# A change to a kernel

A Trainium2 kernel in raw Bass. Each change is traced through the code before it is run; then its result is given, and at the end why.

## The inputs

From the reference program:

~~~python
kernel_name = 'mk_gnn_resnorm_d1_gnn_r32_e8a216'
_drawn_inputs = setup_inputs
def setup_inputs(seed: int=0):
    np.random.seed(seed)
    _w = jnp.asarray
    def _rec_inputs():
        import jax
        import jax.numpy as jnp
        _gk = jax.random.key(seed)
        x = -0.0005121 + 1.001 * jax.random.normal(jax.random.fold_in(_gk, 1), (3125, 64), jnp.float32)
        _s = jax.random.randint(jax.random.fold_in(_gk, 2), (25000,), 0, 3125, jnp.int32)
        _d = jax.random.randint(jax.random.fold_in(_gk, 3), (25000,), 0, 3125, jnp.int32)
        _loop = jnp.arange(3125, dtype=jnp.int32)
        src = jnp.concatenate([_s, _d, _loop])
        dst = jnp.concatenate([_d, _s, _loop])
        _o = jnp.argsort(dst, stable=True)
        src = src[_o]
        dst = dst[_o]
        edge_weight1 = jax.random.uniform(jax.random.fold_in(_gk, 12), (53125, 1), jnp.float32, 0.0, 0.999999)
        return (x, src, dst, edge_weight1)
    x, src, dst, edge_weight1 = _rec_inputs()
    def _L0_gnn_setup():
        import jax, jax.numpy as jnp
        import numpy as np
        N_NODES = 50000
        N_EDGES = 25000
        NODE_NF = 64
        HIDDEN_NF = 128
        def _linear_params(key, fan_in, fan_out):
            kw, kb = jax.random.split(key)
            bound = 1.0 / np.sqrt(fan_in)
            W = jax.random.uniform(kw, (fan_in, fan_out), minval=-bound, maxval=bound, dtype=jnp.float32)
            b = jax.random.uniform(kb, (fan_out,), minval=-bound, maxval=bound, dtype=jnp.float32)
            return (W, b)
        key = jax.random.key(seed)
        ks = jax.random.split(key, 8)
        h = jax.random.normal(ks[0], (N_NODES, NODE_NF), dtype=jnp.float32)
        row = jax.random.randint(ks[1], (N_EDGES,), 0, N_NODES)
        col = jax.random.randint(ks[2], (N_EDGES,), 0, N_NODES)
        dist = jax.random.uniform(ks[3], (N_EDGES, 1), dtype=jnp.float32)
        eW1, eb1 = _linear_params(ks[4], 2 * NODE_NF + 1, HIDDEN_NF)
        eW2, eb2 = _linear_params(ks[5], HIDDEN_NF, HIDDEN_NF)
        nW1, nb1 = _linear_params(ks[6], HIDDEN_NF + NODE_NF, HIDDEN_NF)
        nW2, nb2 = _linear_params(ks[7], HIDDEN_NF, NODE_NF)
        return {'h': h, 'row': row, 'col': col, 'dist': dist, 'eW1': eW1, 'eb1': eb1, 'eW2': eW2, 'eb2': eb2, 'nW1': nW1, 'nb1': nb1, 'nW2': nW2, 'nb2': nb2}
    _L0_gnn_all = _L0_gnn_setup()
    _L0_gnn_in = {k: v for k, v in _L0_gnn_all.items() if k in ('eW1', 'eb1', 'eW2', 'eb2', 'nW1', 'nb1', 'nW2', 'nb2')}
    del _L0_gnn_all
    return {'x': x, 'src': src, 'dst': dst, 'edge_weight1': edge_weight1, 'L0_gnn_eW1': _L0_gnn_in['eW1'], 'L0_gnn_eb1': _L0_gnn_in['eb1'], 'L0_gnn_eW2': _L0_gnn_in['eW2'], 'L0_gnn_eb2': _L0_gnn_in['eb2'], 'L0_gnn_nW1': _L0_gnn_in['nW1'], 'L0_gnn_nb1': _L0_gnn_in['nb1'], 'L0_gnn_nW2': _L0_gnn_in['nW2'], 'L0_gnn_nb2': _L0_gnn_in['nb2']}
def setup_inputs(seed=0):
    import zlib
    import numpy as np
    out = dict(_drawn_inputs(seed))
    spreads = {}
    factors = {'edge_weight1': 39.441, 'L0_gnn_nb1': 4.257}
    for name, (base, spread) in spreads.items():
        noise = np.random.default_rng([zlib.crc32(name.encode()), seed]).standard_normal(out[name].shape)
        drawn = base * np.exp(spread * noise) if base else spread * noise
        out[name] = jnp.asarray(drawn.astype(out[name].dtype))
    for name, factor in factors.items():
        out[name] = (out[name] * factor).astype(out[name].dtype)
    return out
~~~

## The kernel

This version passes the check below. Parts that the changes do not touch are left out, as marked.

~~~python
from contextlib import ExitStack
import concourse.bass as bass
from concourse import mybir
F32 = mybir.dt.float32
BF16 = mybir.dt.bfloat16
I32 = mybir.dt.int32
ALU = mybir.AluOpType
ACT = mybir.ActivationFunctionType
AX = mybir.AxisListType
ENG = mybir.EngineType
NODES, NF, HID = 3125, 64, 128
EDGES = 53125
LO = 125
WIN = NODES // LO
EP = 125
ECOL = EDGES // EP
SLOT = 128
GT = 4
SPLITS = 3
EPS = 1e-5
ROUND = 1.5 * 2.0 ** 23
LOAD = [50, 30, 40, 46, 52, 52, 52, 52, 51]
CHUNKS = len(LOAD)
COL0 = [sum(LOAD[:k]) for k in range(CHUNKS)]
EVEN = [n + n % 2 for n in LOAD]
LEFT = WIN * (SLOT - 1)
def full_tiles(k):
    n = (EP * LOAD[k] + (LEFT if k else 0)) // SLOT
    return n + 1 - n % 2
FULL = [full_tiles(k) for k in range(CHUNKS)]
COLS = [n + WIN for n in FULL]
SURE = [-(-(EP * sum(LOAD[:k + 1]) - LEFT) // SLOT) for k in range(CHUNKS)]
FLUSH = EDGES // SLOT
TILES = FLUSH + WIN
GROUPS = TILES // GT
TABLE = 512
CMAX, NMAX, BATCH = max(COLS), max(EVEN), 6
V = 4
HALF = WIN // 2 + 1
WSPLIT = [(0, HALF), (HALF, WIN)]
RING = 6
AHEAD = 6
HOTS32 = 5
SORTS = 3
ENC = 8192
TAG = 1 << 29
assert sum(LOAD) == ECOL and TILES % GT == 0 and all(n % 2 == 0 for n in LOAD[:-1]) and V * CMAX <= 512
assert all(EP * COL0[k] // SLOT + FULL[k] <= TABLE for k in range(CHUNKS)) and EP * max(LOAD) + SLOT <= 8000
def chunk_of(g):
    for k in range(CHUNKS):
        if GT * (g + 1) <= SURE[k]:
            return k
    return CHUNKS - 1
def laid(k):
    return COLS[k] if k == CHUNKS - 1 else FULL[k]
def batches(k):
    return [(a, min(BATCH, LOAD[k] - a)) for a in range(0, LOAD[k], BATCH)]
MATCH, SCAN, TOTAL, OFFSET, SUM, SLOTS, DEST, WINDOW, SORT, READ, CARRY, CLOSE, ENCODE, NODES_OF, NODE_X, RESIDUAL, LAY = (
    "match", "scan", "total", "offset", "sum", "slots", "dest", "window", "sort", "read", "carry", "close", "encode",
    "nodes_of", "node_x", "residual", "lay")
VECTOR, TENSOR = {}, {}
def at(table, step, *parts):
    table.setdefault(step, []).extend(parts)
def sorts(k, hots, steps):
    for i, (v, t) in enumerate(zip(hots, steps)):
        at(VECTOR, v, (SORT, k, i))
        at(TENSOR, t, (SORT, k, i))
    assert len(hots) == len(steps) == len(batches(k))
def plan():
# ... lines 70 to 81 left out
    at(VECTOR, 6, (WINDOW, 2, 0))
    sorts(2, [5, 6, 6, 7, 7, 8, 8], [6, 6, 7, 7, 8, 8, 8])
    at(TENSOR, 8, (CLOSE, 2, 0))
    at(VECTOR, 7, (NODES_OF, 3, 0))
    at(VECTOR, 9, (READ, 2, 0), (MATCH, 3, 0), (SCAN, 3, 0))
    at(VECTOR, 10, (SCAN, 3, 1), (TOTAL, 3, 0), (ENCODE, 3, 0))
    at(TENSOR, 10, (OFFSET, 3, 0))
    at(VECTOR, 11, (OFFSET, 3, 0), (SUM, 3, 0))
    at(TENSOR, 11, (DEST, 3, 0))
    at(VECTOR, 12, (DEST, 3, 0), (SUM, 3, 1))
    at(TENSOR, 12, (WINDOW, 3, 0))
    at(VECTOR, 13, (WINDOW, 3, 0), (SLOTS, 3, 0), (NODES_OF, 4, 0))
    at(TENSOR, 13, (CARRY, 3, 0))
    sorts(3, [13, 14, 14, 15, 16, 16, 17, 18], [14, 15, 15, 16, 17, 17, 18, 18])
    at(TENSOR, 18, (CLOSE, 3, 0))
    at(VECTOR, 16, (ENCODE, 4, 0))
    at(VECTOR, 19, (READ, 3, 0))
    for k in range(4, CHUNKS):
        r = SURE[k - 1] // GT - 4
        at(VECTOR, r - 17, (MATCH, k, 0))
# ... lines 102 to 112 left out
        sorts(k, range(r - 10, r - 1), range(r - 9, r))
        at(TENSOR, r - 1, (CLOSE, k, 0))
        at(VECTOR, r, (READ, k, 0))
    for n in range(6):
        at(TENSOR, 84 + 2 * n, (NODE_X, n, 0))
    for i in range(4):
        at(VECTOR, 85 + 2 * i, (RESIDUAL, 0, i))
# ... lines 120 to 124 left out
assert all((READ, k, 0) in sum((VECTOR.get(s, []) for s in range(SURE[k - 1] // GT - 3)), []) for k in range(1, CHUNKS))
CODED = {0: (0, COL0[1]), 1: (COL0[1], COL0[2]), 2: (COL0[2], COL0[3]), 3: (COL0[3], COL0[4]), 4: (COL0[4], ECOL)}
CODED_STEP = {5: 2, 11: 3, 17: 4}
BAT0 = [sum(len(batches(j)) for j in range(k)) for k in range(CHUNKS)]
FLUSH_GROUP = FLUSH // GT
TIGHT = FLUSH_GROUP - 4
SPANS = [(max(0, GT * n - FLUSH % GT), GT * n + GT - FLUSH % GT) for n in range(TILES // GT - FLUSH_GROUP)]
assert SPANS[-1][1] == WIN
PAIRS = [(b, min(b + 2, WIN)) for b in range(0, WIN, 2)]
PAIR_SPANS = [(a, min(a + 4, len(PAIRS))) for a in range(0, len(PAIRS), 4)]
PARTS = [(s, b, min(b + 4, WIN)) for s in range(1, SPLITS) for b in range(0, WIN, 4)]
USE_PQ = len(PAIR_SPANS)
USE_PARTS = USE_PQ + len(PAIRS)
USES = USE_PARTS + len(PARTS)
def part_use(s, b1):
    if s == 0:
        return USE_PQ + (b1 + 1) // 2 - 1
    return USE_PARTS + PARTS.index((s, (b1 - 1) // 4 * 4, b1))
OUT_SPANS = [(0, SPANS[1][1])] + SPANS[2:]
OUTS = len(OUT_SPANS)
LAST_SPLIT = [(0, 13), (13, 21), (21, WIN)]
ACT_SQUARES = (0, 1, 3)
ROWS = [(0, 112), (112, LO)]
def build(nc, x, src, dst, edge_weight, eW1, eb1, eW2, eb2, nW1, nb1, nW2, nb2, out):
    with ExitStack() as ctx:
        def sb(name, shape, dt=F32):
            return ctx.enter_context(nc.sbuf_tensor(name, shape, dt))
        def ps(name, shape, dt=F32):
            return ctx.enter_context(nc.psum_tensor(name, shape, dt))
        def sem(name):
            return ctx.enter_context(nc.semaphore(name))
        q_table = nc.dram_tensor("q_table", [NODES, HID], F32).ap()
        slot_table = nc.dram_tensor("slot_table", [1 + SPLITS, TABLE, SLOT], BF16).ap()
# ... lines 158 to 172 left out
        before = sb("before", [128, 128])
        ones = sb("ones", [128, 128])
# ... lines 175 to 182 left out
        n1a_sb = sb("n1a_sb", [HID, HID])
# ... lines 184 to 192 left out
        agg = [sb(f"agg{i}", [HID, NODES]) for i in range(2)]
# ... lines 194 to 203 left out
        in_win = sb("in_win", [EP, WIN * NMAX], BF16)
        count = sb("count", [EP, WIN * NMAX], BF16)
# ... lines 206 to 226 left out
        hT = load_hot_sb[:, 0:4 * GT * LO].rearrange("p (n l) -> p n l", n=4)
        hid_sb = load_hot_sb[:, 4 * GT * LO:6 * GT * LO].rearrange("p (n l) -> p n l", n=2)
# ... lines 229 to 243 left out
        hT_first = sb("hT_first", [HID, LO])
        n2_sum = sb("n2_sum", [HID, 1])
        yc = x_sb[:].rearrange("p (b f) -> p b f", b=WIN)
        square = sb("square", [LO, NF])
        squared = sb("squared", [LO, GT, NF])
        stat = sb("stat", [LO, 4, WIN])
        eps_sb = sb("eps_sb", [LO, 1])
        sort_ps = [ps(f"sort_ps{i}", [128, V, 128]) for i in range(2)]
        flat_ps = [t[:].rearrange("p v c -> p (v c)") for t in sort_ps]
        layT_ps = [t[0:CMAX, 0:256].bitcast(BF16).rearrange("p (v s) -> p v s", v=1 + SPLITS) for t in flat_ps]
        restT_ps = [t[0:V * WIN, 256:320].bitcast(BF16) for t in flat_ps]
        earlier_ps = [t[0:EP, 0:WIN] for t in flat_ps]
        all_ps = [t[0:EP, 32:32 + WIN] for t in flat_ps]
        dest_ps = [t[0:V * WIN, 64:65] for t in flat_ps]
        upto_ps = [t[0:WIN, 66:67] for t in flat_ps]
        window_ps = [t[0:1, 128:256] for t in flat_ps]
        pre_ps = [ps(f"pre_ps{i}", [128, 512]) for i in range(2)]
        e_ps = [ps(f"e_ps{i}", [128, 512]) for i in range(2)]
        seg_ps = [ps(f"seg_ps{i}", [128, 512]) for i in range(2)]
        y_banks = [e_ps[1], seg_ps[1], pre_ps[0], e_ps[0], seg_ps[1], pre_ps[0]]
        hid_banks = [flat_ps[0], flat_ps[1]] * 3 + [pre_ps[1]]
        work_ps = [pre_ps[0], pre_ps[1], e_ps[0], e_ps[1]]
        names = ("src_in src_rest_in dst_in w_landed x_in w1_in b2_in_sem w2_in nodes_in iotas_ready fills_ready zeros_ready "
                 "v_done ident_ready consts_ready agg_clear work_ready work_read wc_in "
                 "b2_ps_ready b2_copied q_stored enc_ready load_ready "
                 "totals_ready offsets_ready dest_ready dests_ready upto_ready window_ready window_read rest_ready restT_ps_ready restT_ready "
                 "to_ready hots_ready sort_mm sorted_ready index_ready sort_read w_split w_parted "
                 "hot_ready layT_ps_ready layT_ready hotT_ready hot32_ready step_ready pre_ready h1_ready e_ready e2_ready seg_ready "
                 "agg_added agg_whole hx_ps_ready hx_ready x_centred hid_ps_ready hid_summed hid_ready y_ready y_read ln_var ln_squares ln_sd ln_done out_stored").split()
        (src_in, src_rest_in, dst_in, w_landed, x_in, w1_in, b2_in_sem, w2_in, nodes_in, iotas_ready, fills_ready, zeros_ready,
         v_done, ident_ready, consts_ready, agg_clear, work_ready, work_read, wc_in,
         b2_ps_ready, b2_copied, q_stored, enc_ready, load_ready,
         totals_ready, offsets_ready, dest_ready, dests_ready, upto_ready, window_ready, window_read, rest_ready, restT_ps_ready, restT_ready,
         to_ready, hots_ready, sort_mm, sorted_ready, index_ready, sort_read, w_split, w_parted,
         hot_ready, layT_ps_ready, layT_ready, hotT_ready, hot32_ready, step_ready, pre_ready, h1_ready, e_ready, e2_ready, seg_ready,
         agg_added, agg_whole, hx_ps_ready, hx_ready, x_centred, hid_ps_ready, hid_summed, hid_ready, y_ready, y_read, ln_var, ln_squares, ln_sd, ln_done, out_stored) = (
            sem(n) for n in names)
        rows_in = [sem(f"rows_in{i}") for i in range(RING)]
        lay_stored = [sem(f"lay_stored{i}") for i in range(2)]
        slots_in = [sem(f"slots_in{i}") for i in range(AHEAD)]
        HOTS = 1 + V
        FILLS = 7
        def first_done(m):
            return (step_ready, m + 1) if m <= TIGHT else (pre_ready, m - TIGHT)
        def second_done(m):
            return (step_ready, m + 3) if m < TIGHT - 1 else (e_ready, m - TIGHT + 2)
        def seg_done(m):
            return (step_ready, m + 5) if m < TIGHT - 3 else (seg_ready, m - TIGHT + 4)
        def seg_bank(m):
            return seg_ps[m % 2 if m < TIGHT else 0]
        def table(t, t0, n, width):
            flat = t[:].rearrange("p t e -> p (t e)")
            at = slice(t0 * width, (t0 + n) * width) if isinstance(t0, int) else bass.ds(t0 * width, n * width)
            return flat[:, at].rearrange("p (t e) -> p t e", e=width)
        def windows_of(t, n):
            b0, b1 = SPANS[n]
            return t[:, 0:(b1 - b0) * LO].rearrange("p (b l) -> p b l", b=b1 - b0)
        block = ctx.enter_context(nc.Block())
        @block.sync
        def _(sp):
            def load_nodes(c0, c1, landed):
                for a, b in ROWS:
                    sp.dma_start(src_i[a:b, c0:c1], src.rearrange("(p t) -> p t", p=EP)[a:b, c0:c1]).then_inc(landed, 16)
            load_nodes(*CODED[0], src_in)
            for a, b in ROWS:
                sp.dma_start(w_in[a:b, :], edge_weight.rearrange("(p t) o -> p (t o)", p=EP)[a:b, :]).then_inc(w_landed, 16)
            for a, b in ROWS:
                sp.dma_start(dst_i[a:b, :], dst.rearrange("(p t) -> p t", p=EP)[a:b, :]).then_inc(dst_in, 16)
            load_nodes(COL0[1], ECOL, src_rest_in)
            sp.dma_start(eb1_sb[:], eb1.rearrange("(f a) -> f a", a=1)).then_inc(w2_in, 16)
            sp.dma_start(bw_in[:, 0, :], eb2.rearrange("(a f) -> a f", a=1)).then_inc(b2_in_sem, 16)
            sp.dma_start(bw_in[:, 1, :], eW1[2 * NF:2 * NF + 1, :]).then_inc(b2_in_sem, 16)
            sp.dma_start(w2_sb[:], eW2).then_inc(w2_in, 16)
            for e in range(2):
                sp.dma_start(n1x_sb[NF * e:NF * e + NF, e, :], nW1[0:NF, :]).then_inc(nodes_in, 16)
            sp.dma_start(n1a_sb[:], nW1[NF:NF + HID, :]).then_inc(nodes_in, 16)
            sp.dma_start(nb1_sb[:], nb1.rearrange("(f a) -> f a", a=1)).then_inc(nodes_in, 16)
            sp.dma_start(n2_sb[:], nW2).then_inc(nodes_in, 16)
            sp.dma_start(nb2_sb[:], nb2.rearrange("(a f) -> a f", a=1).to_broadcast([LO, NF])).then_inc(nodes_in, 16)
            q_rows_out = q_table.rearrange("(p b) f -> p b f", b=WIN)
            for n0, n1 in ((0, 7), (7, len(PAIRS))):
                sp.wait_ge(work_read, USE_PQ + n1)
                b0, b1 = PAIRS[n0][0], PAIRS[n1 - 1][1]
                for a, b in ROWS:
                    sp.dma_start(q_rows_out[a:b, b0:b1, :], q_sb[a:b, b0:b1, :]).then_inc(q_stored, 16)
            sp.wait_ge(b2_copied, SPLITS)
            sp.dma_start(p_table[LO:128].rearrange("p b s f -> p b (s f)"),
                         bw_part[:, 1].rearrange("p s f -> p (s f)").unsqueeze(1).to_broadcast([SPLITS, WIN, SPLITS * HID])) \
                .then_inc(wc_in, 16)
            by_tile = slot_table.rearrange("v t s -> t v s")
            def store_slots(k):
                n = FULL[k]
                sp.wait_ge(layT_ready, k + 1)
                t0 = nc.values_load_multi_w_load_instructions(
                    queue_i[0:1, k:k + 1], engines=(ENG.SP,), min_val=0, max_val=EP * COL0[k] // SLOT,
                    skip_runtime_bounds_check_because="no more full tiles than edges / 128")[1][0] if k else 0
                where = bass.ds(t0, n) if k else slice(0, n)
                sp.dma_start(by_tile[where], layT[0:n]).then_inc(lay_stored[k % 2], 16)
                sp.wait_ge(lay_stored[k % 2], 16 * (k // 2 + 1))
                if k == CHUNKS - 1:
                    sp.dma_start(by_tile[FLUSH:TILES], layT[n:n + WIN]).then_inc(lay_stored[1 - k % 2], 16)
                    sp.wait_ge(lay_stored[1 - k % 2], 16 * ((k - 1) // 2 + 2))
            for g in range(GROUPS):
                if g == 0 or chunk_of(g) != chunk_of(g - 1):
                    store_slots(chunk_of(g))
                if g >= AHEAD:
                    sp.wait_ge(*first_done(g - AHEAD))
                    sp.wait_ge(hotT_ready, g - AHEAD + 1)
                slots = slot_table[:, GT * g:GT * g + GT, :].rearrange("v t s -> v (t s)")
                sp.dma_start(lo_wide[:, g % AHEAD, :], slots[0:1].to_broadcast([128, GT * SLOT])).then_inc(slots_in[g % AHEAD], 16)
                sp.dma_start(hotT[LO:128, g % AHEAD, :], slots[1:1 + SPLITS]).then_inc(slots_in[g % AHEAD], 16)
            for i, (b0, b1) in enumerate(LAST_SPLIT):
                sp.wait_ge(ln_done, i + 1)
                for a, b in ROWS:
                    sp.dma_start(out.rearrange("(p b) f -> p b f", b=WIN)[a:b, b0:b1, :],
                                 yc[a:b, b0:b1, :]).then_inc(out_stored, 16)
            sp.wait_ge(out_stored, 32 * len(LAST_SPLIT))
        @block.scalar
        def _(act):
            A = nc.scalar
# ... lines 364 to 368 left out
            def clear(t):
                A.activation(t[:], ones[:, 0:1].to_broadcast([HID, NODES]), ACT.Copy, scale=0.0).then_inc(agg_clear, 1)
            act.wait_ge(fills_ready, 1)
            clear(agg[0])
            def twice(values):
                return values.unsqueeze(2).to_broadcast([EP, values.shape[1], 2])
            def high(t, a, b):
                return t[:, a:b].bitcast(BF16).rearrange("p (c e) -> p c e", e=2)[:, :, 1]
            def load_twice(v, a, b):
                t = w_in if v == 0 else enc_i[:, v - 1, :]
                A.activation(load[:, a:b, v, :], twice(high(t, a, b)), ACT.Copy).then_inc(load_ready, 1)
            def load_coded(k):
                act.wait_ge(enc_ready, k + 1)
                for v in range(1, V):
                    load_twice(v, *CODED[k])
            def split_weights(k):
                n, c = FULL[k], laid(k)
                bank = sort_ps[k % 2]
                act.wait_ge(sort_read, k + 1)
                if k:
                    act.wait_ge(layT_ps_ready, k)
                A.activation(lay[:, 1, 0:c], bank[:, 0, 0:c], ACT.Copy)
                if k < CHUNKS - 1:
                    A.activation(rest[:], bank[:, :, n:n + WIN], ACT.Copy).then_inc(rest_ready, 1)
                act.wait_ge(w_split, k + 1)
                A.activation(lay[:, 0, 0:c], lo_i[:, 0:c], ACT.Copy)
                A.activation(lay[:, 2:4, 0:c], w_rest[:, 1:3, 0:c], ACT.Copy).then_inc(w_parted, 1)
            def turn_lay(k):
                act.wait_ge(layT_ps_ready, k + 1)
                if k:
                    act.wait_ge(lay_stored[(k - 1) % 2], 16 * ((k - 1) // 2 + 1))
                A.activation(layT[0:laid(k)], layT_ps[k % 2][0:laid(k)], ACT.Copy).then_inc(layT_ready, 1)
            def turn_rest(k):
                act.wait_ge(restT_ps_ready, k)
                A.activation(restT[:], restT_ps[(k - 1) % 2], ACT.Copy).then_inc(restT_ready, 1)
# ... lines 404 to 420 left out
            def copy_part(i):
                s, b0, b1 = PARTS[i]
                act.wait_ge(work_ready, USE_PARTS + i + 1)
                A.activation(p_table[0:LO, b0:b1, s, :],
                             work_ps[(USE_PARTS + i) % 4][0:LO, 0:(b1 - b0) * HID].rearrange("p (b f) -> p b f", b=b1 - b0),
                             ACT.Copy).then_inc(work_read, 1)
# ... lines 427 to 444 left out
            def convert(g):
                act.wait_ge(hot_ready, g + 1)
                if g >= HOTS32:
                    act.wait_ge(*seg_done(g - HOTS32))
                A.activation(hot32[:, g % HOTS32], hot[:, g % 3, :, 0:LO], ACT.Copy).then_inc(hot32_ready, 1)
            def silu1(m):
                act.wait_ge(*first_done(m))
                if m >= 2:
                    act.wait_ge(*second_done(m - 2))
                A.activation(h1[:, m % 2, :], pre_ps[m % 2][:], ACT.Silu, bias=eb1_sb[:, 0:1]).then_inc(h1_ready, 1)
            def silu2(m):
                act.wait_ge(*second_done(m))
                if m >= 2:
                    act.wait_ge(*seg_done(m - 2))
                A.activation(e2[:, m % 2, :], e_ps[m % 2][:], ACT.Silu).then_inc(e2_ready, 1)
            def node_x(n):
                b0, b1 = SPANS[n]
                act.wait_ge(hx_ps_ready, n + 1)
                act.wait_ge(q_stored, 64)
                A.activation(hx[:, b0 * LO:b1 * LO], hid_banks[n][:, 0:(b1 - b0) * LO], ACT.Copy).then_inc(hx_ready, 1)
            def hidden(n):
                b0, b1 = SPANS[n]
                if n == 0:
                    act.wait_ge(nodes_in, 96)
                if n < 6:
                    act.wait_ge(hid_summed, n + 1)
                    before_silu = hid_sb[:, n % 2, :]
                else:
                    act.wait_ge(hid_ps_ready, n + 1)
                    before_silu = hid_banks[n]
                if n >= 5:
                    act.wait_ge(y_ready, n - 4)
                A.activation(hT[:, n % 4, 0:(b1 - b0) * LO] if n else hT_first[:], before_silu[:, 0:(b1 - b0) * LO], ACT.Silu,
                             bias=nb1_sb[:, 0:1]).then_inc(hid_ready, 1)
            def squares(i):
                act.wait_ge(y_read, i + 1)
                for b in range(*OUT_SPANS[i]):
                    summed = sum(OUT_SPANS[j][1] - OUT_SPANS[j][0] for j in ACT_SQUARES if j < i) + b - OUT_SPANS[i][0]
                    act.wait_ge(ln_var, summed)
                    A.activation(square[:], yc[:, b, :], ACT.Square, accum_out=stat[:, 1, b:b + 1]).then_inc(ln_var, 1)
            def deviation(i):
                b0, b1 = LAST_SPLIT[i]
                act.wait_ge(ln_var, sum(OUT_SPANS[j][1] - OUT_SPANS[j][0] for j in ACT_SQUARES if OUT_SPANS[j][1] <= b1))
                act.wait_ge(ln_squares, sum(1 for j in range(OUTS) if j not in ACT_SQUARES and OUT_SPANS[j][1] <= b1))
                A.activation(stat[:, 2, b0:b1], stat[:, 1, b0:b1], ACT.Sqrt, bias=eps_sb[:, 0:1],
                             scale=1.0 / NF).then_inc(ln_sd, 1)
            for m in range(GROUPS):
                if m > TIGHT:
# ... lines 493 to 520 left out
            hidden(4)
            squares(0)
            hidden(5)
            squares(1)
            hidden(6)
            act.wait_ge(fills_ready, FILLS)
            deviation(0)
            squares(3)
            deviation(1)
            deviation(2)
        @block.gpsimd
        def _(pool):
            P = nc.gpsimd
            P.iota(part_i[:], pattern=[[0, 1]], base=0, channel_multiplier=1).then_inc(iotas_ready, 1)
            P.iota(iota_i[:], pattern=[[1, 512]], base=0, channel_multiplier=0).then_inc(iotas_ready, 1)
            P.iota(dest_i[:], pattern=[[128, V], [1, WIN]], base=0, channel_multiplier=0).then_inc(iotas_ready, 1)
            fills = [(ones[:], 1.0), (ones3[:], 1.0), (run_prev[:], 0.0), (carried[:], 0.0), (win_b[:, ECOL:ECOL + 1], -1.0),
                     (queue_f[:], 0.0), (eps_sb[:], EPS)]
            zeros = [(w1_sb[NF:2 * NF, :, 0, :], 0.0), (w1_sb[0:NF, :, 1, :], 0.0), (xT[NF:2 * NF, len(PAIRS) - 1, :], 0.0),
                     (n1x_sb[NF:2 * NF, 0, :], 0.0), (n1x_sb[0:NF, 1, :], 0.0)]
            P.memset(fills[0][0], 1.0).then_inc(fills_ready, 1)
            pool.wait_ge(fills_ready, 1)
            for n, (t, value) in enumerate(zeros):
                pool.wait_ge(zeros_ready, n)
                P.memset(t, value).then_inc(zeros_ready, 1)
            pool.wait_ge(zeros_ready, len(zeros))
            for n, (t, value) in enumerate(fills):
                if n:
                    pool.wait_ge(fills_ready, n)
                    P.memset(t, value).then_inc(fills_ready, 1)
            pool.wait_ge(q_stored, 64)
            for g in range(GROUPS):
                if g == 0 or chunk_of(g) != chunk_of(g - 1):
                    pool.wait_ge(index_ready, chunk_of(g) + 1)
                if g >= RING and g % 2 == 0:
                    pool.wait_ge(*first_done(g + 1 - RING))
                for j in range(GT):
                    P.indirect_dma_start(
                        q_rows[:, g % RING, j, :], None, q_table,
                        bass.IndirectOffsetOnAxis(ap=q_index[:, GT * g + j:GT * g + j + 1], axis=0)
                    ).then_inc(rows_in[g % RING], 16)
        @block.tensor
        def _(pe):
            def mm(o, lhsT, rhs, start, stop, **kw):
                return nc.tensor.matmul(o, lhsT, rhs, start=start, stop=stop, **kw)
            def sort(k, i):
                c, n = COLS[k], BAT0[k] + i
                a, m = batches(k)[i]
                if i == 0:
                    pe.wait_ge(window_read, k + 1)
                pe.wait_ge(hots_ready, HOTS * n + HOTS)
                for b in range(m):
                    last = mm(sort_ps[k % 2][:, :, 0:c], row_hot[:, n % SORTS, b, :], load_hot[:, n % SORTS, b, :, 0:c],
                              a + b == 0, k == 0 and a + b == LOAD[k] - 1)
                last.then_inc(sort_mm, 1)
# ... lines 576 to 644 left out
            def p_parts(n):
                for _ in range(n):
                    p_part(next(parts))
# ... lines 648 to 686 left out
            def second_layer(m):
                pe.wait_ge(h1_ready, m + 1)
                if m >= 2:
                    pe.wait_ge(e2_ready, m - 1)
                mm(e_ps[m % 2][:], ones3[:], b2_rows[:].rearrange("p j f -> p (j f)"), True, False)
                for j in range(GT):
                    last = mm(e_ps[m % 2][:, j * HID:(j + 1) * HID], h1[:, m % 2, j * 128:(j + 1) * 128], w2_sb[:],
                              False, j == GT - 1)
                return last
            def segment(m):
                pe.wait_ge(e2_ready, m + 1)
                pe.wait_ge(hot32_ready, m + 1)
                if m >= TIGHT:
                    pe.wait_ge(agg_added, m * GT)
                elif m >= 2:
                    pe.wait_ge(agg_added, (m - 1) * GT)
                for j in range(GT):
                    last = mm(seg_bank(m)[:, j * LO:(j + 1) * LO], e2[:, m % 2, j * HID:(j + 1) * HID],
                              hot32[:, m % HOTS32, j, :], True, True)
                return last
            def x_part(n, stop):
                b0, b1 = SPANS[n]
                out = windows_of(hid_banks[n], n)
                firsts = [b0 + (b0 + e) % 2 for e in range(2) if b0 + (b0 + e) % 2 < b1]
                for first in firsts:
                    q0, q1 = first // 2, (b1 - 1 - first) // 2 + first // 2 + 1
                    last = mm(out[:, first - b0:b1 - b0:2, :], n1x_sb[:, first % 2, :], xT[:, q0:q1, :],
                              first == firsts[0], stop and first == firsts[-1])
                return last
            def node_x(n):
                pe.wait_ge(layT_ready, CHUNKS)
                pe.wait_ge(nodes_in, 96)
                pe.wait_ge(zeros_ready, 5)
                if n >= 2:
                    pe.wait_ge(hx_ready, n - 1)
                x_part(n, True).then_inc(hx_ps_ready, 1)
            def hidden(n):
                b0, b1 = SPANS[n]
                if n < 2:
                    pe.wait_ge(hx_ready, 6)
                elif n < 6:
                    pe.wait_ge(hid_summed, n - 1)
                pe.wait_ge(agg_whole, n + 1)
                pe.wait_ge(agg_added, GT * (FLUSH_GROUP + n + 1))
                mm(hid_banks[n][:, 0:(b1 - b0) * LO], n1a_sb[:], agg[0][:, b0 * LO:b1 * LO], n < 6, True) \
                    .then_inc(hid_ps_ready, 1)
            def node_out(i):
                b0, b1 = OUT_SPANS[i]
                n = i + 1
                pe.wait_ge(hid_ready, n + 1)
                if i == 0:
                    pe.wait_ge(x_centred, 1)
                if i >= 4:
                    pe.wait_ge(y_read, i - 2)
                for b in range(b0, b1):
                    at = b - SPANS[n][0]
                    h = hT_first[:] if at < 0 else hT[:, n % 4, at * LO:(at + 1) * LO]
                    last = mm(y_banks[i][0:LO, (b - b0) * NF:(b - b0 + 1) * NF], h, n2_sb[:], True, True)
                last.then_inc(y_ready, 1)
            p_parts(2)
            part(LAY, 0, 0)
# ... lines 748 to 758 left out
            for m in range(GROUPS):
# ... lines 760 to 777 left out
                if m == GROUPS - 1:
                    pe.wait_ge(y_read, 1)
                if m > TIGHT:
                    second_layer(m).then_inc(e_ready, 1)
# ... lines 782 to 788 left out
            segment(GROUPS - 1).then_inc(seg_ready, 1)
            hidden(5)
            node_out(1)
            x_part(6, False)
            hidden(6)
            for i in range(2, OUTS):
                node_out(i)
        @block.vector
        def _(dve):
            D = nc.vector
            steps = [0]
            def mark(ins):
                steps[0] += 1
                ins.then_inc(v_done, 1)
                return steps[0]
            def done(step):
                dve.wait_ge(v_done, step)
            def then(ins):
                done(mark(ins))
# ... lines 808 to 823 left out
            def nodes(a, b):
                then(D.tensor_copy(node_f[:, a:b], src_i[:, a:b]))
                then(D.tensor_scalar(lo_t[:, a:b], node_f[:, a:b], 1.0 / WIN, -(WIN // 2) / WIN, ALU.mult, ALU.add))
                then(D.tensor_scalar(lo_f[:, a:b], lo_t[:, a:b], ROUND, -ROUND, ALU.add, ALU.add))
                then(D.scalar_tensor_tensor(win_b[:, a:b], lo_f[:, a:b], -float(WIN), node_f[:, a:b], ALU.mult, ALU.add))
            def encode(a, b):
                bits = w_in[:, a:b].bitcast(I32)
                mark(D.tensor_scalar(enc_t[:, 0, a:b], bits, 15, 16, ALU.bitwise_and, ALU.logical_shift_left))
                mark(D.tensor_scalar(enc_t[:, 1, a:b], lo_f[:, a:b], float(1 << 20), float(TAG + (1 << 20)), ALU.mult, ALU.add))
                then(D.tensor_scalar(enc_i[:, 1, a:b], bits, 12, 0x0FFF0000, ALU.logical_shift_left, ALU.bitwise_and))
                mark(D.tensor_scalar(enc_i[:, 0, a:b], dst_i[:, a:b], 16, TAG, ALU.logical_shift_left, ALU.bitwise_or))
                mark(D.tensor_scalar(enc_i[:, 1, a:b], enc_i[:, 1, a:b], TAG, None, ALU.bitwise_or))
                D.tensor_tensor(enc_i[:, 2, a:b], enc_t[:, 0, a:b], enc_t[:, 1, a:b], ALU.bitwise_or).then_inc(enc_ready, 1)
            added, picked, scanned = {}, {}, {}
            def part(name, k, i):
# ... lines 839 to 849 left out
                        iota_w[:].unsqueeze(2).to_broadcast(shape), ALU.is_equal))
                elif name == SCAN:
                    a, b = (m * w for w in WSPLIT[i])
                    done(scanned[k, 0])
                    scanned[k, i + 1] = mark(D.tensor_tensor_scan(
                        count[:, a:b], ones[0:EP, 0:1].to_broadcast([EP, b - a]), in_win[:, a:b], 0.0, ALU.mult, ALU.add))
                elif name == TOTAL:
                    done(scanned[k, 2])
                    mark(D.tensor_copy(run_end[:], count3[:, :, m - 1]))
# ... lines 859 to 881 left out
                elif name == SUM:
# ... lines 883 to 887 left out
                                p3[h], count3[:, :, a:b], base[:].unsqueeze(2).to_broadcast([EP, WIN, b - a]), ALU.add))
                    a, b = halves[i]
                    done(added[i])
                    then(D.tensor_tensor(p3[i], p3[i], win3[:, :, a:b], ALU.mult))
                    picked[i] = mark(D.tensor_reduce(slot[:, a:b], p3[i].rearrange("p b t -> p t b"), AX.X, ALU.add))
                elif name == SLOTS:
                    done(picked[1])
# ... lines 895 to 951 left out
            def queue(k):
                if k and k not in starts:
                    starts[k] = nc.values_load_multi_w_load_instructions(
                        queue_i[0:1, k:k + 1], engines=(ENG.DVE,), min_val=0, max_val=EP * COL0[k] // SLOT,
                        skip_runtime_bounds_check_because="no more full tiles than edges / 128")[1][0]
                return starts.get(k, 0)
            def pairs(ap):
                return ap.rearrange("p v (a b) -> p v a b", b=2)
# ... lines 960 to 967 left out
                def iota(width):
                    return iota0_b[0:EP, 0:width].rearrange("p (a b) -> p a b", b=2).unsqueeze(1) \
                        .to_broadcast([EP, m, width // 2, 2])
                def each(t, width):
                    return t.unsqueeze(2).to_broadcast([EP, m, width // 2, 2])
# ... lines 973 to 1016 left out
            def one_hots(g):
                if g >= 3:
                    dve.wait_ge(hot32_ready, g - 2)
                D.tensor_tensor(pairs(hot[:, g % 3]),
                                iota1_b[:].rearrange("p (a b) -> p a b", b=2)[:, 0:63].unsqueeze(1).to_broadcast([128, GT, 63, 2]),
                                lo2[:, GT * g:GT * g + GT, :].unsqueeze(2).to_broadcast([128, GT, 63, 2]),
                                ALU.is_equal).then_inc(hot_ready, 1)
            def one_hots_turned(g):
                dve.wait_ge(slots_in[g % AHEAD], 32 * (g // AHEAD + 1))
                D.tensor_scalar(hotT[0:LO, g % AHEAD, :], lo_wide[0:LO, g % AHEAD, :], next_p[0:LO, 0:1], None,
                                ALU.is_equal).then_inc(hotT_ready, 1)
            def add_segments(m):
                if m <= FLUSH_GROUP:
                    windows = nc.values_load_multi_w_load_instructions(
                        agg_at[0:1, GT * m:GT * m + GT], engines=(ENG.DVE,), min_val=0, max_val=(WIN - 1) * LO,
                        skip_runtime_bounds_check_because="a window's number is a count of 24 comparisons")[1]
                    dve.wait_ge(*seg_done(m))
                    for j in range(GT):
                        if m * GT + j >= 2:
                            dve.wait_ge(agg_added, m * GT + j - 1)
                        o = agg[j % 2][:, bass.ds(windows[j], LO)]
                        D.tensor_tensor(o, o, seg_bank(m)[:, j * LO:(j + 1) * LO], ALU.add).then_inc(agg_added, 1)
                else:
                    dve.wait_ge(agg_whole, m - FLUSH_GROUP + 1)
                    dve.wait_ge(*seg_done(m))
                    for j in range(GT):
                        o = agg[0][:, (GT * m + j - FLUSH) * LO:(GT * m + j - FLUSH + 1) * LO]
                        D.tensor_tensor(o, o, seg_bank(m)[:, j * LO:(j + 1) * LO], ALU.add).then_inc(agg_added, 1)
            def merge(n):
                b0, b1 = SPANS[n]
                dve.wait_ge(agg_added, GT * (FLUSH_GROUP + 1))
                o = agg[0][:, b0 * LO:b1 * LO]
                D.tensor_tensor(o, o, agg[1][:, b0 * LO:b1 * LO], ALU.add).then_inc(agg_whole, 1)
            def add_x(n):
                b0, b1 = SPANS[n]
                if n < 2:
                    dve.wait_ge(hx_ready, 6)
                else:
                    dve.wait_ge(hid_ready, n - 1)
                dve.wait_ge(hid_ps_ready, n + 1)
                D.tensor_tensor(hid_sb[:, n % 2, 0:(b1 - b0) * LO], hid_banks[n][:, 0:(b1 - b0) * LO], hx[:, b0 * LO:b1 * LO],
                                ALU.add).then_inc(hid_summed, 1)
            def add_out(i):
                b0, b1 = OUT_SPANS[i]
                w = b1 - b0
                if i == 0:
                    dve.wait_ge(x_centred, 1)
                dve.wait_ge(y_ready, i + 1)
                D.tensor_tensor(yc[:, b0:b1, :], yc[:, b0:b1, :],
                                y_banks[i][0:LO, 0:w * NF].rearrange("p (b f) -> p b f", b=w), ALU.add).then_inc(y_read, 1)
            def squares(i):
                b0, b1 = OUT_SPANS[i]
                dve.wait_ge(y_read, i + 1)
                then(D.tensor_tensor(squared[:, 0:b1 - b0, :], yc[:, b0:b1, :], yc[:, b0:b1, :], ALU.mult))
                D.tensor_reduce(stat[:, 1, b0:b1], squared[:, 0:b1 - b0, :], AX.X, ALU.add).then_inc(ln_squares, 1)
                dve.wait_ge(ln_squares, sum(1 for j in range(i + 1) if j not in ACT_SQUARES))
            def scale(i):
                b0, b1 = LAST_SPLIT[i]
                dve.wait_ge(ln_sd, i + 1)
                then(D.reciprocal(stat[:, 0, b0:b1], stat[:, 2, b0:b1]))
                D.tensor_tensor(yc[:, b0:b1, :], yc[:, b0:b1, :],
                                stat[:, 0, b0:b1].unsqueeze(2).to_broadcast([LO, b1 - b0, NF]), ALU.mult).then_inc(ln_done, 1)
            dve.wait_ge(fills_ready, FILLS)
            dve.wait_ge(src_in, 32)
# ... lines 1081 to 1124 left out
            add_x(4)
            add_segments(GROUPS - 1)
            add_x(5)
            for i in range(1, OUTS):
                add_out(i)
                if i not in ACT_SQUARES:
                    squares(i)
            for i in range(len(LAST_SPLIT)):
                scale(i)
_INS = ["x", "src", "dst", "edge_weight1", "L0_gnn_eW1", "L0_gnn_eb1", "L0_gnn_eW2", "L0_gnn_eb2",
        "L0_gnn_nW1", "L0_gnn_nb1", "L0_gnn_nW2", "L0_gnn_nb2"]
def kernel(**inputs):
# ... lines 1137 to 1142 left out
    for name in _INS:
        a = _np.ascontiguousarray(inputs[name])
        arrays[f"in_{name}_dram"] = a
        args.append(nc.dram_tensor(f"in_{name}_dram", a.shape, _mybir.dt.from_np(a.dtype), kind="ExternalInput").ap())
    args.append(nc.dram_tensor("out_0_dram", (NODES, NF), _mybir.dt.float32, kind="ExternalOutput").ap())
# ... lines 1148 to 1151 left out
~~~

## The check

Each version is built for the chip and then run in the instruction-level simulator with its race detector on. The run must end, and the outputs must be finite and agree with the reference within bounds. A version can fail by a data race, a semaphore race, a deadlock, NaN or inf, wrong values, a read of memory that it has not written, or a refusal by the build. The simulator fills memory that was never written with NaN and refuses most reads of bytes that still belong to an earlier tile.

## Change 1, to the kernel above

~~~diff
--- before.py
+++ after.py
@@ -19,7 +19,7 @@
 SPLITS = 3
 EPS = 1e-5
 ROUND = 1.5 * 2.0 ** 23
-LOAD = [50, 30, 40, 46, 52, 52, 52, 52, 51]
+LOAD = [50, 30, 40, 42, 54, 52, 52, 52, 53]
 CHUNKS = len(LOAD)
 COL0 = [sum(LOAD[:k]) for k in range(CHUNKS)]
 EVEN = [n + n % 2 for n in LOAD]
@@ -82,20 +82,21 @@
     at(VECTOR, 6, (WINDOW, 2, 0))
     sorts(2, [5, 6, 6, 7, 7, 8, 8], [6, 6, 7, 7, 8, 8, 8])
     at(TENSOR, 8, (CLOSE, 2, 0))
-    at(VECTOR, 7, (NODES_OF, 3, 0))
-    at(VECTOR, 9, (READ, 2, 0), (MATCH, 3, 0), (SCAN, 3, 0))
-    at(VECTOR, 10, (SCAN, 3, 1), (TOTAL, 3, 0), (ENCODE, 3, 0))
-    at(TENSOR, 10, (OFFSET, 3, 0))
-    at(VECTOR, 11, (OFFSET, 3, 0), (SUM, 3, 0))
-    at(TENSOR, 11, (DEST, 3, 0))
-    at(VECTOR, 12, (DEST, 3, 0), (SUM, 3, 1))
-    at(TENSOR, 12, (WINDOW, 3, 0))
-    at(VECTOR, 13, (WINDOW, 3, 0), (SLOTS, 3, 0), (NODES_OF, 4, 0))
-    at(TENSOR, 13, (CARRY, 3, 0))
-    sorts(3, [13, 14, 14, 15, 16, 16, 17, 18], [14, 15, 15, 16, 17, 17, 18, 18])
-    at(TENSOR, 18, (CLOSE, 3, 0))
+    at(VECTOR, 7, (NODES_OF, 3, 0), (MATCH, 3, 0))
+    at(VECTOR, 8, (SCAN, 3, 0))
+    at(VECTOR, 9, (READ, 2, 0), (SCAN, 3, 1), (TOTAL, 3, 0))
+    at(TENSOR, 9, (OFFSET, 3, 0))
+    at(VECTOR, 10, (OFFSET, 3, 0), (SUM, 3, 0), (ENCODE, 3, 0))
+    at(TENSOR, 10, (DEST, 3, 0))
+    at(VECTOR, 11, (DEST, 3, 0), (SUM, 3, 1))
+    at(TENSOR, 11, (WINDOW, 3, 0))
+    at(VECTOR, 12, (WINDOW, 3, 0), (SLOTS, 3, 0))
+    at(TENSOR, 12, (CARRY, 3, 0))
+    sorts(3, [12, 13, 13, 14, 15, 16, 17], [13, 14, 14, 15, 16, 17, 17])
+    at(TENSOR, 17, (CLOSE, 3, 0))
+    at(VECTOR, 11, (NODES_OF, 4, 0))
     at(VECTOR, 16, (ENCODE, 4, 0))
-    at(VECTOR, 19, (READ, 3, 0))
+    at(VECTOR, 18, (READ, 3, 0))
     for k in range(4, CHUNKS):
         r = SURE[k - 1] // GT - 4
         at(VECTOR, r - 17, (MATCH, k, 0))
@@ -113,7 +114,7 @@
         sorts(k, range(r - 10, r - 1), range(r - 9, r))
         at(TENSOR, r - 1, (CLOSE, k, 0))
         at(VECTOR, r, (READ, k, 0))
-    for n in range(6):
+    for n in range(7):
         at(TENSOR, 84 + 2 * n, (NODE_X, n, 0))
     for i in range(4):
         at(VECTOR, 85 + 2 * i, (RESIDUAL, 0, i))
@@ -248,6 +249,7 @@
         squared = sb("squared", [LO, GT, NF])
         stat = sb("stat", [LO, 4, WIN])
         eps_sb = sb("eps_sb", [LO, 1])
+        root = sb("root", [LO, 1])
         sort_ps = [ps(f"sort_ps{i}", [128, V, 128]) for i in range(2)]
         flat_ps = [t[:].rearrange("p v c -> p (v c)") for t in sort_ps]
         layT_ps = [t[0:CMAX, 0:256].bitcast(BF16).rearrange("p (v s) -> p v s", v=1 + SPLITS) for t in flat_ps]
@@ -257,11 +259,12 @@
         dest_ps = [t[0:V * WIN, 64:65] for t in flat_ps]
         upto_ps = [t[0:WIN, 66:67] for t in flat_ps]
         window_ps = [t[0:1, 128:256] for t in flat_ps]
+        one_ps = [t[0:EP, 511:512] for t in flat_ps]
         pre_ps = [ps(f"pre_ps{i}", [128, 512]) for i in range(2)]
         e_ps = [ps(f"e_ps{i}", [128, 512]) for i in range(2)]
         seg_ps = [ps(f"seg_ps{i}", [128, 512]) for i in range(2)]
         y_banks = [e_ps[1], seg_ps[1], pre_ps[0], e_ps[0], seg_ps[1], pre_ps[0]]
-        hid_banks = [flat_ps[0], flat_ps[1]] * 3 + [pre_ps[1]]
+        hid_banks = [flat_ps[0], flat_ps[1]] * 3 + [flat_ps[0]]
         work_ps = [pre_ps[0], pre_ps[1], e_ps[0], e_ps[1]]
         names = ("src_in src_rest_in dst_in w_landed x_in w1_in b2_in_sem w2_in nodes_in iotas_ready fills_ready zeros_ready "
                  "v_done ident_ready consts_ready agg_clear work_ready work_read wc_in "
@@ -269,14 +272,14 @@
                  "totals_ready offsets_ready dest_ready dests_ready upto_ready window_ready window_read rest_ready restT_ps_ready restT_ready "
                  "to_ready hots_ready sort_mm sorted_ready index_ready sort_read w_split w_parted "
                  "hot_ready layT_ps_ready layT_ready hotT_ready hot32_ready step_ready pre_ready h1_ready e_ready e2_ready seg_ready "
-                 "agg_added agg_whole hx_ps_ready hx_ready x_centred hid_ps_ready hid_summed hid_ready y_ready y_read ln_var ln_squares ln_sd ln_done out_stored").split()
+                 "agg_added agg_whole hx_ps_ready hx_ready x_centred hid_ps_ready hid_summed hid_ready y_ready y_read ln_var ln_squares ln_sd ln_done ln_inverse ln_first out_stored").split()
         (src_in, src_rest_in, dst_in, w_landed, x_in, w1_in, b2_in_sem, w2_in, nodes_in, iotas_ready, fills_ready, zeros_ready,
          v_done, ident_ready, consts_ready, agg_clear, work_ready, work_read, wc_in,
          b2_ps_ready, b2_copied, q_stored, enc_ready, load_ready,
          totals_ready, offsets_ready, dest_ready, dests_ready, upto_ready, window_ready, window_read, rest_ready, restT_ps_ready, restT_ready,
          to_ready, hots_ready, sort_mm, sorted_ready, index_ready, sort_read, w_split, w_parted,
          hot_ready, layT_ps_ready, layT_ready, hotT_ready, hot32_ready, step_ready, pre_ready, h1_ready, e_ready, e2_ready, seg_ready,
-         agg_added, agg_whole, hx_ps_ready, hx_ready, x_centred, hid_ps_ready, hid_summed, hid_ready, y_ready, y_read, ln_var, ln_squares, ln_sd, ln_done, out_stored) = (
+         agg_added, agg_whole, hx_ps_ready, hx_ready, x_centred, hid_ps_ready, hid_summed, hid_ready, y_ready, y_read, ln_var, ln_squares, ln_sd, ln_done, ln_inverse, ln_first, out_stored) = (
             sem(n) for n in names)
         rows_in = [sem(f"rows_in{i}") for i in range(RING)]
         lay_stored = [sem(f"lay_stored{i}") for i in range(2)]
@@ -353,7 +356,7 @@
                 sp.dma_start(lo_wide[:, g % AHEAD, :], slots[0:1].to_broadcast([128, GT * SLOT])).then_inc(slots_in[g % AHEAD], 16)
                 sp.dma_start(hotT[LO:128, g % AHEAD, :], slots[1:1 + SPLITS]).then_inc(slots_in[g % AHEAD], 16)
             for i, (b0, b1) in enumerate(LAST_SPLIT):
-                sp.wait_ge(ln_done, i + 1)
+                sp.wait_ge(*((ln_done, i) if i else (ln_first, 1)))
                 for a, b in ROWS:
                     sp.dma_start(out.rearrange("(p b) f -> p b f", b=WIN)[a:b, b0:b1, :],
                                  yc[a:b, b0:b1, :]).then_inc(out_stored, 16)
@@ -466,15 +469,10 @@
                 b0, b1 = SPANS[n]
                 if n == 0:
                     act.wait_ge(nodes_in, 96)
-                if n < 6:
-                    act.wait_ge(hid_summed, n + 1)
-                    before_silu = hid_sb[:, n % 2, :]
-                else:
-                    act.wait_ge(hid_ps_ready, n + 1)
-                    before_silu = hid_banks[n]
+                act.wait_ge(hid_summed, n + 1)
                 if n >= 5:
                     act.wait_ge(y_ready, n - 4)
-                A.activation(hT[:, n % 4, 0:(b1 - b0) * LO] if n else hT_first[:], before_silu[:, 0:(b1 - b0) * LO], ACT.Silu,
+                A.activation(hT[:, n % 4, 0:(b1 - b0) * LO] if n else hT_first[:], hid_sb[:, n % 2, 0:(b1 - b0) * LO], ACT.Silu,
                              bias=nb1_sb[:, 0:1]).then_inc(hid_ready, 1)
             def squares(i):
                 act.wait_ge(y_read, i + 1)
@@ -521,9 +519,10 @@
             hidden(4)
             squares(0)
             hidden(5)
-            squares(1)
             hidden(6)
             act.wait_ge(fills_ready, FILLS)
+            A.activation(root[:], eps_sb[:], ACT.Sqrt)
+            squares(1)
             deviation(0)
             squares(3)
             deviation(1)
@@ -559,6 +558,10 @@
                         q_rows[:, g % RING, j, :], None, q_table,
                         bass.IndirectOffsetOnAxis(ap=q_index[:, GT * g + j:GT * g + j + 1], axis=0)
                     ).then_inc(rows_in[g % RING], 16)
+            b0, b1 = LAST_SPLIT[0]
+            pool.wait_ge(ln_inverse, 1)
+            P.tensor_tensor(yc[:, b0:b1, :], yc[:, b0:b1, :],
+                            stat[:, 0, b0:b1].unsqueeze(2).to_broadcast([LO, b1 - b0, NF]), ALU.mult).then_inc(ln_first, 1)
         @block.tensor
         def _(pe):
             def mm(o, lhsT, rhs, start, stop, **kw):
@@ -704,14 +707,14 @@
                     last = mm(seg_bank(m)[:, j * LO:(j + 1) * LO], e2[:, m % 2, j * HID:(j + 1) * HID],
                               hot32[:, m % HOTS32, j, :], True, True)
                 return last
-            def x_part(n, stop):
+            def x_part(n):
                 b0, b1 = SPANS[n]
                 out = windows_of(hid_banks[n], n)
                 firsts = [b0 + (b0 + e) % 2 for e in range(2) if b0 + (b0 + e) % 2 < b1]
                 for first in firsts:
                     q0, q1 = first // 2, (b1 - 1 - first) // 2 + first // 2 + 1
                     last = mm(out[:, first - b0:b1 - b0:2, :], n1x_sb[:, first % 2, :], xT[:, q0:q1, :],
-                              first == firsts[0], stop and first == firsts[-1])
+                              first == firsts[0], first == firsts[-1])
                 return last
             def node_x(n):
                 pe.wait_ge(layT_ready, CHUNKS)
@@ -719,16 +722,16 @@
                 pe.wait_ge(zeros_ready, 5)
                 if n >= 2:
                     pe.wait_ge(hx_ready, n - 1)
-                x_part(n, True).then_inc(hx_ps_ready, 1)
+                x_part(n).then_inc(hx_ps_ready, 1)
             def hidden(n):
                 b0, b1 = SPANS[n]
                 if n < 2:
-                    pe.wait_ge(hx_ready, 6)
-                elif n < 6:
+                    pe.wait_ge(hx_ready, len(SPANS))
+                else:
                     pe.wait_ge(hid_summed, n - 1)
                 pe.wait_ge(agg_whole, n + 1)
                 pe.wait_ge(agg_added, GT * (FLUSH_GROUP + n + 1))
-                mm(hid_banks[n][:, 0:(b1 - b0) * LO], n1a_sb[:], agg[0][:, b0 * LO:b1 * LO], n < 6, True) \
+                mm(hid_banks[n][:, 0:(b1 - b0) * LO], n1a_sb[:], agg[0][:, b0 * LO:b1 * LO], True, True) \
                     .then_inc(hid_ps_ready, 1)
             def node_out(i):
                 b0, b1 = OUT_SPANS[i]
@@ -789,7 +792,6 @@
             segment(GROUPS - 1).then_inc(seg_ready, 1)
             hidden(5)
             node_out(1)
-            x_part(6, False)
             hidden(6)
             for i in range(2, OUTS):
                 node_out(i)
@@ -850,9 +852,15 @@
                         iota_w[:].unsqueeze(2).to_broadcast(shape), ALU.is_equal))
                 elif name == SCAN:
                     a, b = (m * w for w in WSPLIT[i])
+                    one = ones[0:EP, 0:1]
+                    if k >= 2:
+                        one = one_ps[k % 2]
+                        if i == 0:
+                            dve.wait_ge(restT_ready, k - 1)
+                            then(D.tensor_copy(one, ones[0:EP, 0:1]))
                     done(scanned[k, 0])
                     scanned[k, i + 1] = mark(D.tensor_tensor_scan(
-                        count[:, a:b], ones[0:EP, 0:1].to_broadcast([EP, b - a]), in_win[:, a:b], 0.0, ALU.mult, ALU.add))
+                        count[:, a:b], one.to_broadcast([EP, b - a]), in_win[:, a:b], 0.0, ALU.mult, ALU.add))
                 elif name == TOTAL:
                     done(scanned[k, 2])
                     mark(D.tensor_copy(run_end[:], count3[:, :, m - 1]))
@@ -888,7 +896,8 @@
                                 p3[h], count3[:, :, a:b], base[:].unsqueeze(2).to_broadcast([EP, WIN, b - a]), ALU.add))
                     a, b = halves[i]
                     done(added[i])
-                    then(D.tensor_tensor(p3[i], p3[i], win3[:, :, a:b], ALU.mult))
+                    mark(D.tensor_tensor(p3[i][:, 0:HALF], p3[i][:, 0:HALF], win3[:, 0:HALF, a:b], ALU.mult))
+                    then(D.tensor_tensor(p3[i][:, HALF:WIN], p3[i][:, HALF:WIN], win3[:, HALF:WIN, a:b], ALU.mult))
                     picked[i] = mark(D.tensor_reduce(slot[:, a:b], p3[i].rearrange("p b t -> p t b"), AX.X, ALU.add))
                 elif name == SLOTS:
                     done(picked[1])
@@ -1050,7 +1059,7 @@
             def add_x(n):
                 b0, b1 = SPANS[n]
                 if n < 2:
-                    dve.wait_ge(hx_ready, 6)
+                    dve.wait_ge(hx_ready, len(SPANS))
                 else:
                     dve.wait_ge(hid_ready, n - 1)
                 dve.wait_ge(hid_ps_ready, n + 1)
@@ -1070,10 +1079,13 @@
                 then(D.tensor_tensor(squared[:, 0:b1 - b0, :], yc[:, b0:b1, :], yc[:, b0:b1, :], ALU.mult))
                 D.tensor_reduce(stat[:, 1, b0:b1], squared[:, 0:b1 - b0, :], AX.X, ALU.add).then_inc(ln_squares, 1)
                 dve.wait_ge(ln_squares, sum(1 for j in range(i + 1) if j not in ACT_SQUARES))
+            def inverse(i):
+                b0, b1 = LAST_SPLIT[i]
+                dve.wait_ge(ln_sd, i + 1)
+                D.reciprocal(stat[:, 0, b0:b1], stat[:, 2, b0:b1]).then_inc(ln_inverse, 1)
             def scale(i):
                 b0, b1 = LAST_SPLIT[i]
-                dve.wait_ge(ln_sd, i + 1)
-                then(D.reciprocal(stat[:, 0, b0:b1], stat[:, 2, b0:b1]))
+                dve.wait_ge(ln_inverse, i + 1)
                 D.tensor_tensor(yc[:, b0:b1, :], yc[:, b0:b1, :],
                                 stat[:, 0, b0:b1].unsqueeze(2).to_broadcast([LO, b1 - b0, NF]), ALU.mult).then_inc(ln_done, 1)
             dve.wait_ge(fills_ready, FILLS)
@@ -1125,11 +1137,16 @@
             add_x(4)
             add_segments(GROUPS - 1)
             add_x(5)
-            for i in range(1, OUTS):
+            add_out(1)
+            add_x(6)
+            for i in range(2, OUTS):
                 add_out(i)
                 if i not in ACT_SQUARES:
                     squares(i)
-            for i in range(len(LAST_SPLIT)):
+                if i == 4:
+                    inverse(0)
+            for i in range(1, len(LAST_SPLIT)):
+                inverse(i)
                 scale(i)
 _INS = ["x", "src", "dst", "edge_weight1", "L0_gnn_eW1", "L0_gnn_eb1", "L0_gnn_eW2", "L0_gnn_eb2",
         "L0_gnn_nW1", "L0_gnn_nb1", "L0_gnn_nW2", "L0_gnn_nb2"]
~~~

### Trace

**1. The hunks, in order.**
- `LOAD` changes at entries 3, 4 and 8 (46, 52, 51 become 42, 54, 53), and every table made from it.
- The chunk 3 schedule moves about one step earlier, with seven sort batches.
- `NODE_X` runs for n = 0..6.
- `root` [125,1] is new.
- `one_ps` is new: column 511 of each sort bank.
- `hid_banks[6]` becomes `flat_ps[0]`.
- Semaphores `ln_inverse` and `ln_first` are new, and the first output store waits `ln_first`.
- ACT: `hidden` always reads `hid_sb`. A Sqrt into `root` is added, and `squares(1)` moves after `hidden(6)`.
- Pool multiplies `yc[:, 0:13]`.
- PE: `x_part` loses its open group, and the hx waits become 7.
- DVE: `SCAN` reads a PSUM one, the `SUM` product is split, `inverse` is separated from `scale`, and `add_x(6)` is added.

**2. Do the new sizes hold?** The sum is 50+30+40+42+54+52+52+52+53 = 425. All but the last are even. For 54 columns, (6750+3175)//128 = 77, so `COLS` = 102; for 53, 9800//128 = 76, made 77, also 102. V*CMAX = 408 ≤ 512. Chunk 8 has COL0 = 372, 46500//128 = 363, and 363+77 = 440 ≤ 512. 125*54+128 = 6878 ≤ 8000. NMAX becomes 54, so `in_win` and `count` each grow 100 bytes per partition. The growth is small and the SBUF total cannot be formed from the printed lines. The odd last load reads the extra column `win_b[:, ECOL]`, filled with -1.0.

**3. Do the schedule lists match?** Chunk 3 has 42/6 = 7 batches and both lists hold 7. Chunks 4 to 8 have 9 batches and both ranges hold 9. SURE[2] = 93, limit 93//4-3 = 20, and READ 3 is at 18. SURE[3] = 134 gives r = 29, with MATCH 4 at 12. SURE[4..7] = 187, 237, 288, 339 give r = 42, 55, 68, 80. The smallest gap there is 12. The READ assertion holds.

**4. Chunk 3 data order.** NODES_OF 3 precedes MATCH 3 inside step 7. Chunk 2's first hot is at 5, so its slots exist before MATCH 3 overwrites `in_win`. NODES_OF 4 at 11 precedes MATCH 4 at 12, and SUM 3 ends at 11. ENCODE 3 at 10 precedes the ACT load of `CODED_STEP` 11, and the first hot is at 12. Ring of three: batch 3's hots at 14 need matmul 0 at 13; batch 4 at 15 needs matmul 1 at 14; batch 6 at 17 needs matmul 3 at 15. None of these turns backwards.

**5. Is `one_ps` overwritten or in a busy bank?** Column 511 is v = 3, column 127. Sort writes reach 384+101 = 485, and the views end by column 320. Chunk k uses bank k%2, last used by chunk k-2. `turn_rest(k-1)` reads `restT_ps[(k-2) % 2]`, the same bank, and is increment k-1 of `restT_ready`: exactly what `dve.wait_ge(restT_ready, k - 1)` asks. For k = 3 it is 2, bank 1. For k = 8 it is 7, bank 0. Chunk k-1 sorts in the other bank. Chunk k's OFFSET matmul comes after TOTAL, which does `done(scanned[k, 2])`.

**6. What of the lay transpose in that bank?** `turn_lay(k-2)` reads it too. Its place relative to `turn_rest(k-1)` on ACT is in left-out lines. Chunk 0's LAY is printed before the main loop. For the last chunks, READ k-2 is many steps before SCAN k: 55 against about 64 for k = 8. No printed line shows an overlap.

**7. Can the new wait deadlock?** The tightest printed pair is chunk 4: MATCH at 12, scans after it, CARRY 3 on PE at 12. CARRY 3's operand comes from `split_weights(2)`, after READ 2 at 9, so nothing printed makes it need DVE's scan of chunk 4. ACT's call site is left out and is not guessed at.

**8. Is the scan legal?** It has one PSUM tensor input (`one`) and one SBUF input (`in_win`). The Trainium skill, "PSUM — Partial Sum Buffer", allows VectorE one tensor input from PSUM and 4-byte writes there; the copy writes fp32. `then(...)` waits for the copy before it is read. The second scan reads the same untouched column.

**9. The split product.** HALF = 13 gives windows 0..12 and 13..24, disjoint. The `then` waits for a `v_done` total that includes the preceding `mark`, so the reduce sees both.

**10. Window group 6.** FLUSH = 415, FLUSH_GROUP = 103, and there are 7 spans, the last (21,25). `x_part(6)`: firsts are 22 and 21, with q ranges 11:13 and 10:12. Only the first matmul has start, and the columns are disjoint. It writes `flat_ps[0]` after `hx_ready` 5, when `node_x(4)` has been read out. Who writes `hx[:, 2625:3125]`? ACT `node_x(6)`, whose call is in left-out lines, as is the size of `hx`. Readers wait `len(SPANS)` = 7.

**11. The tail, run by hand.** PE `hidden(5)` waits `hid_summed` 4 and `node_out(1)` waits `hid_ready` 3. PE `hidden(6)` waits `hid_summed` 5, so `add_x(4)` has read bank 0, and `agg_added` 440, given by `add_segments(109)`. DVE `add_out(1)` waits `y_ready` 2. `add_x(6)` waits `hid_ready` 5, which frees `hid_sb` slot 0, and `hid_ps_ready` 7. ACT `hidden(6)` waits `hid_summed` 7 and `y_ready` 2; its slot 6%4 = 2 was read by `node_out(1)`. Each wait points to something earlier.

**12. Norm on ACT and DVE.** `squares(1)` waits `y_read` 2, given before `add_x(6)`. `deviation(0)` waits `ln_var` 5+4 = 9 and `ln_squares` 1 from `squares(2)`. `inverse(0)` comes after `squares(4)`, so no cycle forms. `deviation(1)` needs 13 and 2, `deviation(2)` 13 and 3. All are issued before `inverse(1)` and `inverse(2)`. The Sqrt into `root` follows `fills_ready` 7, and nobody reads `root`.

**13. Does Pool race on `yc`?** It writes windows 0..12 in SBUF. DVE's `squares(2)` waited `y_read` 3, so the three adds landed. `squares(2)`'s own read is closed by its `then`. ACT's nine square reads are closed by `ln_var` 9 before `ln_sd` 1, then `ln_inverse` 1. DVE's `add_out(5)` is on 21..24 and ACT's `squares(3)` on 13..16, both disjoint. Pool reads `stat[:, 0, 0:13]`; the later inverses write 13..24.

**14. Stores.** i = 0 waits `ln_first` 1. i = 1 and 2 wait `ln_done` 1 and 2, given by `scale(1)` and `scale(2)`, which wait `ln_inverse` 2 and 3. The counts agree, and every increment of each comes from one engine.

**15. Weighing.** No printed line yields a fault. The riskiest new access is DVE's use of `one_ps[k % 2]` inside a shared bank, closed by `dve.wait_ge(restT_ready, k - 1)`. What remains is in left-out lines: ACT's calls of `node_x(6)`, `turn_rest` and `turn_lay`. If one were wrong, a hang would be the likeliest result. The forecast is a pass.

Verdict before the run: it passes the check (chance of passing: 84 in 100).

### Result

The version passed the check. It also gave the right result on a Trainium2 chip.

## Why change 1 passed

A near version failed with a data race:

~~~text
PsumBankConflict: PSUM bank conflict (core 0): DVE WRITE(sort_ps1) and the earlier Activation READ(sort_ps1) both use PSUM bank 1, partitions 0-31, and nothing orders them: the earlier instruction is Activation instruction #94 and engine DVE is only synchronized with Activation instructions through #91.
Prior Instruction I-774 : ACT Activation wait:S[restT_ps_ready]>=2 out=[dt.bfloat16@restT_set:[[128, 100], [1, 128]]] in=[dt.bfloat16@sort_ps1_set+512:[[1024, 100], [1, 128]], 0, 1, 0] func=ActivationFunctionType.Copy  update:S[restT_ready]++1
[cut]
~~~

From that version to this one:

~~~diff
--- before.py
+++ after.py
@@ -857,5 +857,5 @@
                         one = one_ps[k % 2]
                         if i == 0:
-                            dve.wait_ge(w_parted, k - 1)
+                            dve.wait_ge(restT_ready, k - 1)
                             then(D.tensor_copy(one, ones[0:EP, 0:1]))
                     done(scanned[k, 0])
~~~

The weakest place is the new PSUM write and read in `SCAN`. `one_ps[k % 2]` is column 511 of a sort bank, clear of ACT's columns. The bytes being apart does not help: the message, and the Trainium skill's "PSUM — Partial Sum Buffer", forbid two engines in one bank and quadrant at once, even at different columns.

For k = 3, DVE copies a one into bank 1. `turn_rest(2)` reads `restT_ps[1]`, the same bank, to carry chunk 1's rest into chunk 2. The near version waited `w_parted` >= k - 1, here 2. That is given by the end of `split_weights(1)`, before `turn_rest(2)` runs. Its message fits: DVE was synchronized with Activation through #91, while the read that waits `restT_ps_ready` >= 2 is #94.

This version has `dve.wait_ge(restT_ready, k - 1)`. `turn_rest(2)` itself gives the second increment, so the wait ends after that read. For k = 8 it asks for 7, given by `turn_rest(7)` on bank 0. The two scans and the copy all come behind that wait.

The trace in hindsight. The forecast was right. Step 5 decided it: it tied increment k-1 of `restT_ready` to the read of the same bank, for k = 3 and k = 8, and step 15 named this as the riskiest access. Step 6 (place of `turn_lay`), step 7 (ACT's call sites) and step 10 (call of `node_x(6)`, size of `hx`) rested on left-out lines. The pass settles them for the simulated run, and the chip gave the right result. The near message bears out step 5 for k = 3 only; the other chunks under the old wait were not reported.

To carry over. When a VectorE operand is moved into a spare column of a shared PSUM bank, list every other engine's access to that bank and check that the wait counts the last of them, not an earlier instruction of the same engine.
